# A change to a kernel

A Trainium2 kernel in Tile for eight cores. Each change is traced through the code before it is run; then its result is given, and at the end why.

## The kernel

This version passes the check below.

~~~python
import itertools
from concourse import bass, mybir
from concourse.libnrt import PhysicalAddress, get_dma_mask_from_physical, logical_to_physical_core_id
from concourse.masks import make_identity
BF = mybir.dt.bfloat16
F32 = mybir.dt.float32
ACT = mybir.ActivationFunctionType
ALU = mybir.AluOpType
ENG = mybir.EngineType
NEG = -(2.0**100)
def input_shard_spec():
    return {}
def kernel(tc, ins, outs):
    nc = tc.nc
    x = ins["L0_attn_x"]
    out = outs[0]
    groups = [list(range(8))]
    with (
        tc.sbuf_pool(name="const", bufs=1) as cp,
        tc.sbuf_pool(name="work", bufs=2) as wp,
        tc.psum_pool(name="ps_s", bufs=2) as ps_s,
        tc.psum_pool(name="ps_o", bufs=1) as ps_o,
        tc.psum_pool(name="ps_a", bufs=3) as ps_a,
        tc.manual_schedule(engines={ENG.PE, ENG.Activation, ENG.DVE, ENG.Pool}),
    ):
        braw = cp.tile([1, 320], BF, name="braw")
        brow = cp.tile([128, 704], BF, name="brow")
        x_sb = cp.tile([128, 5, 256], BF, name="x_sb")
        wq = cp.tile([128, 2, 256], BF, name="wq")
        wk = cp.tile([128, 2, 64], BF, name="wk")
        wv = cp.tile([128, 2, 64], BF, name="wv")
        wo = cp.tile([128, 2, 256], BF, name="wo")
        wr = cp.tile([128, 2, 256], BF, name="wr")
        wkf = cp.tile([128, 2, 256], BF, name="wkf")
        wvf = cp.tile([128, 2, 256], BF, name="wvf")
        vm = cp.tile([16, 128], BF, name="vm")
        junk = cp.tile([128, 128], BF, name="junk")
        dummy = cp.tile([128, 1], F32, name="dummy")
        ident = cp.tile([128, 128], BF, name="ident")
        row0 = cp.tile([128, 128], BF, name="row0")
        nhalf = cp.tile([128, 1], F32, name="nhalf")
        gm = cp.tile([128, 4], F32, name="gm")
        mm = cp.tile([128, 64], BF, name="mm")
        mx = cp.tile([128, 64], BF, name="mx")
        lm = cp.tile([128, 2, 128], BF, name="lm")
        lx = cp.tile([128, 2, 128], BF, name="lx")
        tbl = cp.tile([128, 2, 8], F32, name="tbl")
        core = cp.tile([128, 2], F32, name="core")
        wk2 = cp.tile([128, 2, 4, 2, 16], BF, name="wk2")
        wq2 = cp.tile([128, 2, 2, 4, 32], BF, name="wq2")
        xT = cp.tile([128, 2, 640], BF, name="xT")
        kr = cp.tile([128, 640], BF, name="kr")
        k4 = cp.tile([128, 4, 640], BF, name="k4")
        qT = cp.tile([128, 2, 514], BF, name="qT")
        vv = cp.tile([128, 9, 4, 32], BF, name="vv")
        vx = cp.tile([128, 4, 2, 4, 32], BF, name="vx")
        starts = [0, 128, 256, 384, 512, 64, 192, 320, 448]
        muc = cp.tile([128, 8], F32, name="muc")
        rl = cp.tile([128, 5, 16], F32, name="rl")
        o_sb = cp.tile([128, 5, 256], BF, name="o_sb")
        zT = cp.tile([128, 2, 514], BF, name="zT")
        z_sb = cp.tile([128, 5, 256], BF, name="z_sb")
        mine = cp.tile([128, 4, 256], BF, name="mine")
        every = cp.tile([128, 7, 4, 256], BF, name="every")
        outv = out[0].rearrange("(r t p) f -> t p r f", r=8, t=4)
        def kxn(ap):
            return ap.rearrange("(o p) n -> p o n", p=128)
        def xrows(start, n):
            return x[0, bass.ds(start, n), :].rearrange("(t p) c -> p t c", p=128)
        pid = nc.sync.partition_id()
        nc.scalar.dma_start(wk[:], kxn(ins["L0_attn_Wk"][:, :]))
        nc.scalar.dma_start(wq[:], kxn(ins["L0_attn_Wq"][:, :]))
        nc.sync.dma_start(x_sb[:, 1:3, :], xrows(pid * 512, 256))
        nc.sync.dma_start(x_sb[:, 0:1, :], xrows((pid * 512 + 3968) % 4096, 128))
        nc.sync.dma_start(x_sb[:, 3:5, :], xrows(pid * 512 + 256, 256))
        nc.sync.dma_start(wv[:], kxn(ins["L0_attn_Wv"][:, :]))
        nc.sync.dma_start(wkf[:], kxn(ins["L0_ffn_W_k"][:, :]))
        for e in range(2):
            for jj in range(2):
                nc.sync.dma_start(wo[64 * jj : 64 * jj + 64, e, :],
                                  ins["L0_attn_Wo"].rearrange("(g j e d) n -> j e g d n", g=4, j=2, e=2)[jj, e])
        nc.sync.dma_start(wr[:], kxn(ins["L0_ffn_W_r"][:, :]))
        nc.sync.dma_start(wvf[:], kxn(ins["L0_ffn_W_v"][:, :]))
        nc.gpsimd.dma_start(braw[:, 0:256], ins["L0_attn_bq"][:].unsqueeze(0))
        nc.gpsimd.dma_start(braw[:, 256:320], ins["L0_attn_bk"][:].unsqueeze(0))
        nc.vector.memset(junk[:], 0.0)
        nc.scalar.activation(dummy[:], junk[:, 0:1], ACT.Exp)
        nc.vector.memset(ident[:], 0.0)
        nc.vector.memset(mm[:], 0.0)
        nc.gpsimd.affine_select(out=ident[:], in_=ident[:], compare_op=ALU.not_equal, fill=1.0,
                                base=0, pattern=[[-1, 128]], channel_multiplier=1)
        for hf in range(2):
            rows = slice(64 * hf, 64 * hf + 64)
            nc.gpsimd.affine_select(out=mm[rows, :], in_=mm[rows, :], compare_op=ALU.is_ge, fill=NEG,
                                    base=0, pattern=[[1, 64]], channel_multiplier=-1)
        nc.vector.memset(brow[:], 0.0)
        nc.vector.memset(row0[:], 0.0)
        nc.vector.memset(row0[0:1, :], 1.0)
        nc.vector.memset(lm[:], 0.0)
        nc.vector.memset(tbl[:], 0.0)
        nc.vector.memset(tbl[:, 0, 0:1], 1.0)
        nc.vector.memset(tbl[:, 1, 1:8], 1.0)
        nc.vector.memset(nhalf[:], -0.5)
        nc.vector.memset(vv[:, :, :, 16:32], 1.0)
        nc.vector.memset(vm[:], 0.0)
        nc.vector.memset(vx[0:64, :, 1], 0.0)
        nc.vector.memset(vx[64:128, :, 0], 0.0)
        for e in range(2):
            nc.vector.tensor_copy(wk2[:, :, :, e, :], wk[:].rearrange("p o (g d) -> p o g d", g=4))
        for o in range(2):
            nc.vector.tensor_copy(wq2[:, o].rearrange("p j g r -> p g j r"),
                                  wq[:, o, :].rearrange("p (g j r) -> p g j r", g=4, j=2))
        nc.vector.tensor_copy(brow[0:1, 256:384].rearrange("a (g e d) -> a g e d", g=4, e=2),
                              braw[:, 256:320].rearrange("a (g d) -> a g d", g=4).unsqueeze(2).to_broadcast([1, 4, 2, 16]))
        nc.vector.tensor_copy(brow[0:1, 0:256].rearrange("a (j g r) -> a g j r", j=2, g=4),
                              braw[:, 0:256].rearrange("a (g j r) -> a g j r", g=4, j=2))
        ppid = nc.gpsimd.partition_id()
        nc.gpsimd.tensor_copy(core[:], tbl[:, :, bass.ds(ppid, 1)].rearrange("p a b -> p (a b)"))
        nc.gpsimd.dma_start(brow[0:1, 384:448], ins["L0_attn_bv"][:].unsqueeze(0))
        nc.gpsimd.dma_start(vm[0:2, :], ins["L0_ffn_mu_r"][:].rearrange("(o p) -> o p", p=128))
        nc.gpsimd.dma_start(vm[2:4, :], ins["L0_ffn_mu_k"][:].rearrange("(o p) -> o p", p=128))
        nc.gpsimd.dma_start(brow[0:1, 448:704], ins["L0_attn_bo"][:].unsqueeze(0))
        def part(shape, dtype=F32):
            return ps_a.tile([128] + shape, dtype, name="part", tag="a")
        def masks():
            for hf in range(2):
                rows = slice(64 * hf, 64 * hf + 64)
                idr = ident[rows, 64 * hf : 64 * hf + 64]
                nc.vector.tensor_copy(lm[rows, :, 64:128], idr.unsqueeze(1).to_broadcast([64, 2, 64]))
                nc.vector.tensor_copy(lx[rows].rearrange("p a (b c) -> p (a b) c", b=2),
                                      idr.unsqueeze(1).to_broadcast([64, 4, 64]))
            nc.vector.tensor_reduce(gm[:], ident[:].rearrange("p (h i d) -> p i h d", h=2, i=4), axis=mybir.AxisListType.XY,
                                    op=ALU.add)
            nc.vector.tensor_scalar(mx[:], mm[:], -1.0, NEG, op0=ALU.mult, op1=ALU.add)
            for hf in range(2):
                nc.vector.memset(lm[64 * hf : 64 * hf + 1, :, 64:128], 0.0)
                nc.vector.memset(mm[64 * hf : 64 * hf + 1, :], NEG)
            for hf in range(2):
                row = slice(64 * hf, 64 * hf + 1)
                nc.gpsimd.tensor_copy(lm[row, 1, 0:64], core[row, 0:1].to_broadcast([1, 64]))
                nc.gpsimd.tensor_copy(lx[row, 1, :].rearrange("p (b c) -> p b c", b=2)[:, :, 1:64],
                                      core[row, 0:1].unsqueeze(1).to_broadcast([1, 2, 63]))
        warm_ps = ps_o.tile([128, 2, 256], F32, name="warm_ps", tag="o")
        xtp = ps_s.tile([128, 8, 2, 128], BF, name="xtp", tag="s")
        def warm(n):
            for i in range(n):
                nc.tensor.matmul(warm_ps[:, 0, :], lhsT=junk[:], rhs=junk[:, 0:1].to_broadcast([128, 256]), start=True, stop=True)
        def columns(dst, src, n):
            pc = part([16], BF)
            nc.tensor.transpose(pc[:], src[:], ident[0:16, 0:16])
            nc.vector.tensor_copy(dst, pc[:, 0:n])
        def copy(eng, dst, src):
            if eng == "v":
                nc.vector.tensor_copy(dst, src)
            else:
                nc.scalar.copy(dst, src)
        def xt(t):
            for o in range(2):
                nc.tensor.transpose(xtp[:, t, o, :], x_sb[:, t, 128 * o : 128 * o + 128], ident[:])
        def xt_copy(t0, t1, eng):
            for t in range(t0, t1):
                copy(eng, xT[:, :, 128 * t : 128 * t + 128], xtp[:, t])
        def kproj(t0, t1, eng):
            c0, c1 = 128 * t0, 128 * t1
            pk = part([256], F32)
            for o in range(2):
                nc.tensor.matmul(pk[:, 0 : c1 - c0], lhsT=wk2[:, o].rearrange("p g e d -> p (g e d)"),
                                 rhs=xT[:, o, c0:c1], start=(o == 0), stop=False)
            nc.tensor.matmul(pk[:, 0 : c1 - c0], lhsT=brow[:, 256:384], rhs=row0[:, 0:1].to_broadcast([128, c1 - c0]), start=False, stop=True)
            copy(eng, kr[:, c0:c1], pk[:, 0 : c1 - c0])
        def kmask(t0, t1, which=range(4)):
            c0, c1 = 128 * t0, 128 * t1
            for i in which:
                nc.vector.tensor_scalar(k4[:, i, c0:c1], kr[:, c0:c1], gm[:, i : i + 1], None, op0=ALU.mult)
        def qproj(t, eng):
            n = 1 if t == 0 else 128
            q0 = 127 if t == 0 else 128 * t
            d0 = 512 if t == 0 else q0 - 128
            pq = part([2, 128], F32)
            for jj in range(2):
                for o in range(2):
                    nc.tensor.matmul(pq[:, jj, 0:n], lhsT=wq2[:, o, jj].rearrange("p g r -> p (g r)"),
                                     rhs=xT[:, o, q0 : q0 + n], start=(jj == 0 and o == 0), stop=False, skip_group_check=True)
                nc.tensor.matmul(pq[:, jj, 0:n], lhsT=brow[:, 128 * jj : 128 * jj + 128],
                                 rhs=row0[:, 0:1].to_broadcast([128, n]), start=False, stop=(jj == 1), skip_group_check=True)
            copy(eng, qT[:, :, d0 : d0 + n], pq[:, :, 0:n])
        def vproj(w0, w1):
            pv = part([4, 64], F32)
            for w in range(w0, w1):
                for o in range(2):
                    nc.tensor.matmul(pv[:, w - w0, :], lhsT=xT[:, o, starts[w] : starts[w] + 128], rhs=wv[:, o, :],
                                     start=(w == w0 and o == 0), stop=False, skip_group_check=True)
            n = w1 - w0
            nc.tensor.matmul(pv[:, 0:n, :], lhsT=row0[:, 0:128], rhs=brow[:, 384:448].unsqueeze(1).to_broadcast([128, n, 64]),
                             start=False, stop=True, skip_group_check=True)
            nc.vector.tensor_copy(vv[:, w0:w1, :, 0:16], pv[:, 0:n, :].rearrange("p w (g d) -> p w g d", g=4))
            e1 = min(w1, 4)
            if w0 < e1:
                for par in range(2):
                    q = slice(64 * par, 64 * par + 64)
                    nc.gpsimd.tensor_copy(vx[q, w0:e1, par], vv[q, w0:e1])
        def head(v, jj):
            return 4 * (v // 2) + 2 * jj + v % 2
        probs = {}
        ids = itertools.count()
        pend = {}
        def scores(p, kind, fill_n=0):
            s = ps_s.tile([128, 1024], F32, name="s", tag="s")
            if kind == 2:
                l, m = lx[:, 1 if p == 0 else 0, :], mx
            else:
                l, m = lm[:, 1 if p + kind == 0 else 0, :], mm
            for hf in list(range(2)) * (fill_n + 1):
                rows = slice(64 * hf, 64 * hf + 64)
                nc.tensor.matmul(s[:, 512 * hf : 512 * hf + 512], lhsT=l[rows],
                                 rhs=m[rows, :].unsqueeze(1).to_broadcast([64, 8, 64]),
                                 start=True, stop=False, skip_group_check=True)
            for i in range(4):
                for hf in range(2):
                    rows = slice(64 * hf, 64 * hf + 64)
                    c = 512 * hf + 128 * i
                    for par in range(2) if kind == 2 else (kind,):
                        b = 2 * p + par
                        if kind == 2:
                            dst, k0, n = s[64 * par : 64 * par + 64, c : c + 128], 64 * b, 64
                        else:
                            dst, k0, n = s[:, c : c + 128], 64 + 64 * b, 128
                        nc.tensor.matmul(dst, lhsT=k4[rows, i, k0 : k0 + n], rhs=qT[rows, :, 64 * b : 64 * b + 64],
                                         start=False, stop=(i == 3), skip_group_check=True)
            pr = wp.tile([128, 1024], BF, name=f"p{kind}", tag=f"p{kind}")
            nc.scalar.activation(pr[:], s[:], ACT.Exp, scale=0.25)
            probs[p, kind] = pr
        def pcols(g):
            c = 512 * (g // 2) + 256 * (g % 2)
            return slice(c, c + 256)
        def values(p):
            po = ps_o.tile([128, 2, 256], F32, name="po", tag="o")
            probs["o"] = po
            for par in range(2):
                win = (5 + p) if par == 0 else p + 1
                for g in range(4):
                    nc.tensor.matmul(po[32 * g : 32 * g + 32, par, :], lhsT=vv[:, win, g, :],
                                     rhs=probs[p, par][:, pcols(g)], start=(par == 0), stop=False, skip_group_check=True)
                for g in range(4):
                    nc.tensor.matmul(po[32 * g : 32 * g + 32, par, :], lhsT=vx[:, p, par, g, :],
                                     rhs=probs[p, 2][:, pcols(g)], start=False, stop=(par == 1), skip_group_check=True)
        def values_out(t, eng):
            n = 1 if t == 0 else 64
            a = 1 if t == 0 else 2
            oT = cp.tile([128, 4, 2, 64], BF, name=f"oT{next(ids)}")
            copy(eng, oT[:, :, 0:a, 0:n].rearrange("p f a q -> p a f q"),
                 probs["o"][:, 0:a, 0 : 4 * n].rearrange("p a (f q) -> p a f q", f=4))
            pend["oT", t] = oT
        def normalize(t):
            n, oT = rows_of(t), pend["oT", t]
            pt = part([16, 32], BF)
            for f in range(4):
                nc.tensor.transpose(pt[0:n, 4 * f : 4 * f + 4, :].rearrange("p g d -> p (g d)"),
                                    oT[:, f].rearrange("p a q -> p (a q)")[:, 0:n], ident[:])
            nc.vector.reciprocal(rl[0:n, t, :], pt[0:n, :, 16])
            nc.vector.tensor_tensor(o_sb[0:n, t, :].rearrange("p (h d) -> p h d", h=16), pt[0:n, :, 0:16],
                                    rl[0:n, t, :].unsqueeze(2).to_broadcast([n, 16, 16]), op=ALU.mult)
        def scores_halo():
            s = ps_s.tile([128, 2, 512], F32, name="s", tag="s")
            for i in range(4):
                for hf in range(2):
                    rows = slice(64 * hf, 64 * hf + 64)
                    nc.tensor.matmul(s[:, hf, 2 * i : 2 * i + 2], lhsT=k4[rows, i, 0:128], rhs=qT[rows, :, 512:513],
                                     start=(i == 0), stop=(i == 3), skip_group_check=True)
            ph = wp.tile([128, 2, 8], BF, name="ph", tag="ph")
            nc.scalar.activation(ph[:], s[:, :, 0:8], ACT.Exp, scale=0.25)
            probs["halo"] = ph
        def values_halo():
            ph = probs["halo"]
            po = ps_o.tile([128, 2, 256], F32, name="po", tag="o")
            probs["o"] = po
            for g in range(4):
                c = 4 * (g % 2)
                nc.tensor.matmul(po[32 * g : 32 * g + 32, 0, 0:4], lhsT=vv[:, 0, g, :], rhs=ph[:, g // 2, c : c + 4],
                                 start=True, stop=True, skip_group_check=True)
        def layernorm(dst, src, n, eng="v"):
            st = cp.tile([128, 6], F32, name=f"st{next(ids)}")
            mv = cp.tile([128, 2], F32, name=f"mv{next(ids)}")
            ve = cp.tile([128, 2], F32, name=f"ve{next(ids)}")
            nc.vector.bn_stats(st[0:n, :], src)
            nc.vector.bn_aggr(mv[0:n, :], st[0:n, :])
            nc.vector.tensor_scalar(ve[0:n, 1:2], mv[0:n, 1:2], 1e-5, None, op0=ALU.add)
            nc.gpsimd.tensor_tensor(ve[0:n, 0:1], ve[0:n, 1:2], nhalf[0:n, :], op=ALU.pow)
            if eng == "v":
                return lambda: nc.vector.tensor_scalar(dst, src, mv[0:n, 0:1], ve[0:n, 0:1], op0=ALU.subtract,
                                                       op1=ALU.mult)
            nc.vector.scalar_tensor_tensor(ve[0:n, 1:2], mv[0:n, 0:1], -1.0, ve[0:n, 0:1], op0=ALU.mult, op1=ALU.mult)
            return lambda: nc.scalar.activation(dst, src, ACT.Identity, scale=ve[0:n, 0:1], bias=ve[0:n, 1:2])
        def rows_of(t):
            return 1 if t == 0 else 128
        def o_transpose(t, eng):
            n = rows_of(t)
            pt = part([2, 128], BF)
            for o in range(2):
                nc.tensor.transpose(pt[:, o, 0:n], o_sb[0:n, t, 128 * o : 128 * o + 128], ident[0:n, 0:n])
            oT = cp.tile([128, 2, 128], BF, name=f"oTn{next(ids)}")
            copy(eng, oT[:, :, 0:n], pt[:, :, 0:n])
            pend["oTn", t] = oT
        def project_out(t):
            n, oT = rows_of(t), pend["oTn", t]
            y = part([256])
            xs = slice(127, 128) if t == 0 else slice(0, 128)
            nc.tensor.matmul(y[0:n, :], lhsT=ident[:, xs], rhs=x_sb[:, t, :], start=True, stop=False)
            nc.tensor.matmul(y[0:n, :], lhsT=row0[:, 0:n], rhs=brow[:, 448:704], start=False, stop=False)
            for o in range(2):
                nc.tensor.matmul(y[0:n, :], lhsT=oT[:, o, 0:n], rhs=wo[:, o, :], start=False, stop=(o == 1))
            pend["z", t] = layernorm(z_sb[0:n, t, :], y[0:n, :], n)
        def z_apply(t):
            pend["z", t]()
        def z_transpose(t):
            n = rows_of(t)
            pz = part([2, 128], BF)
            for o in range(2):
                nc.tensor.transpose(pz[:, o, 0:n], z_sb[0:n, t, 128 * o : 128 * o + 128], ident[0:n, 0:n])
            if t == 0:
                nc.vector.tensor_scalar(zT[:, :, 0:1], pz[:, :, 0:1], core[:, 1:2], None, op0=ALU.mult)
            else:
                nc.vector.tensor_copy(zT[:, :, 128 * t - 127 : 128 * t + 1], pz[:])
        wT = {}
        def ffn_weight(name, eng):
            w = {"r": wr, "k": wkf, "v": wvf}[name]
            pw = part([2, 256], BF)
            for co in range(2):
                for do in range(2):
                    nc.tensor.transpose(pw[:, co, 128 * do : 128 * do + 128],
                                        w[:, do, 128 * co : 128 * co + 128], ident[:])
            wt = cp.tile([128, 2, 256], BF, name=f"w{name}T")
            if name == "v":
                if eng == "v":
                    nc.vector.tensor_scalar(wt[:], pw[:], 0.5, None, op0=ALU.mult)
                else:
                    nc.scalar.activation(wt[:], pw[:], ACT.Copy, scale=0.5)
            else:
                copy(eng, wt[:], pw[:])
            wT[name] = wt
        def ffn_scale(name, s, eng):
            ws = cp.tile([128, 2, 256], BF, name=f"w{name}T{s}")
            for co in range(2):
                c = 4 * s + (0 if name == "r" else 2) + co
                eng.tensor_scalar(ws[:, co, :], wT[name][:, co, :], muc[:, c : c + 1], None, op0=ALU.mult)
            wT[name, s] = ws
        def zs(t, s, o):
            c = 128 * t - 127 - s
            return zT[:, o, c : c + 128]
        def ffn_k(t):
            pk = part([2, 128], F32)
            for m in range(2):
                for s in range(2):
                    for o in range(2):
                        nc.tensor.matmul(pk[:, m, :], lhsT=wT["k", s][:, o, 128 * m : 128 * m + 128], rhs=zs(t, s, o),
                                         start=(m == 0 and s == 0 and o == 0), stop=(m == 1 and s == 1 and o == 1),
                                         skip_group_check=True)
            kl = cp.tile([128, 2, 128], BF, name=f"kl{next(ids)}")
            nc.scalar.activation(kl[:], pk[:], ACT.Relu)
            ka = cp.tile([128, 2, 128], BF, name=f"ka{next(ids)}")
            nc.vector.tensor_tensor(ka[:], kl[:], kl[:], op=ALU.mult)
            pend["ka", t] = ka
        def ffn_r(t):
            pr = part([256], F32)
            for s in range(2):
                for o in range(2):
                    nc.tensor.matmul(pr[:], lhsT=zs(t, s, o), rhs=wT["r", s][:, o, :],
                                     start=(s == 0 and o == 0), stop=(s == 1 and o == 1))
            th = cp.tile([128, 256], F32, name=f"th{next(ids)}")
            nc.scalar.activation(th[:], pr[:], ACT.Tanh, scale=0.5)
            pend["th", t] = th
        def ffn_v(t):
            ka = pend["ka", t]
            pv = part([256], F32)
            for m in range(2):
                nc.tensor.matmul(pv[:], lhsT=ka[:, m, :], rhs=wT["v"][:, m, :], start=(m == 0), stop=(m == 1))
            gt = cp.tile([128, 256], F32, name=f"gt{next(ids)}")
            nc.vector.scalar_tensor_tensor(gt[:], pend["th", t][:], 1.0, pv[:], op0=ALU.add, op1=ALU.mult)
            u = cp.tile([128, 256], F32, name=f"u{next(ids)}")
            (nc.gpsimd if t < 4 else nc.vector).tensor_tensor(u[:], gt[:], z_sb[:, t, :], op=ALU.add)
            pend["out", t] = layernorm(mine[:, t - 1, :], u[:], 128)
        def out_apply(t):
            pend["out", t]()
        def send(cc, t):
            for arm in tc.SwitchCoreId([ENG.Pool, ENG.SP], n=256):
                rank = arm.logical % 8
                if rank:
                    dst = logical_to_physical_core_id(arm.logical - rank, arm.node_id_4, trn_type="TRN2")
                    pa = PhysicalAddress.from_phys(dst, node_id=arm.node_id_4)
                    cc.remote_dma(every[:, rank - 1, t, :], mine[:, t, :], remote_sem=cc.sems[t], pid=pa.pnc,
                                  routing_id=pa.rid, dma_engine_mask=get_dma_mask_from_physical(arm.pa.phys, dst))
                else:
                    if t == 0:
                        cc.wait_entry_barrier(synchronizes=[every[:]])
                    inc = 0
                    for r in range(1, 8):
                        src = logical_to_physical_core_id(arm.logical + r, arm.node_id_4, trn_type="TRN2")
                        inc += bin(get_dma_mask_from_physical(src, arm.pa.phys)).count("1")
                    cc.wait_inc(cc.sems[t], inc, acquire=[every[:, :, t, :]])
                    nc.sync.dma_start(outv[t][:, 0, :], mine[:, t, :])
                    nc.sync.dma_start(outv[t][:, 1:8, :], every[:, :, t, :])
        warm(15)
        xt(1)
        xt_copy(1, 2, "v")
        xt(0)
        warm(1)
        xt_copy(0, 1, "s")
        masks()
        warm(2)
        xt(2)
        xt(3)
        xt(4)
        kproj(0, 2, "s")
        qproj(1, "v")
        kmask(0, 2)
        xt_copy(2, 3, "s")
        xt_copy(3, 4, "s")
        xt_copy(4, 5, "s")
        warm(4)
        scores(0, 0)
        kproj(2, 4, "v")
        qproj(2, "v")
        kmask(2, 4)
        scores(0, 1)
        vproj(0, 2)
        vproj(5, 6)
        scores(0, 2)
        columns(muc[:, 0:4], vm, 4)
        nc.vector.tensor_scalar(muc[:, 4:8], muc[:, 0:4], -1.0, 1.0, op0=ALU.mult, op1=ALU.add)
        ffn_weight("r", "v")
        scores(1, 0)
        values(0)
        values_out(1, "v")
        qproj(0, "v")
        ffn_scale("r", 0, nc.gpsimd)
        vproj(2, 3)
        vproj(6, 7)
        normalize(1)
        scores(1, 1)
        kproj(4, 5, "v")
        qproj(3, "v")
        kmask(4, 5)
        o_transpose(1, "s")
        scores(1, 2)
        project_out(1)
        vproj(3, 5)
        vproj(7, 9)
        ffn_scale("r", 1, nc.vector)
        scores(2, 0)
        values(1)
        values_out(2, "v")
        z_apply(1)
        scores_halo()
        qproj(4, "v")
        normalize(2)
        scores(2, 1)
        z_transpose(1)
        values_halo()
        values_out(0, "s")
        ffn_weight("k", "v")
        o_transpose(2, "s")
        normalize(0)
        scores(2, 2)
        project_out(2)
        ffn_scale("k", 0, nc.vector)
        o_transpose(0, "s")
        scores(3, 0)
        values(2)
        values_out(3, "v")
        project_out(0)
        ffn_scale("k", 1, nc.vector)
        z_apply(2)
        normalize(3)
        scores(3, 1)
        z_transpose(2)
        ffn_weight("v", "s")
        z_apply(0)
        o_transpose(3, "s")
        scores(3, 2)
        z_transpose(0)
        project_out(3)
        ffn_k(2)
        ffn_k(1)
        values(3)
        values_out(4, "v")
        ffn_r(1)
        ffn_v(1)
        normalize(4)
        z_apply(3)
        ffn_r(2)
        o_transpose(4, "s")
        z_transpose(3)
        with tc.collective(replica_groups=groups, shared_outs=[every[:]], sems=4) as cc:
            ffn_v(2)
            project_out(4)
            out_apply(1)
            send(cc, 0)
            ffn_k(3)
            ffn_r(3)
            z_apply(4)
            out_apply(2)
            ffn_v(3)
            send(cc, 1)
            z_transpose(4)
            ffn_k(4)
            ffn_r(4)
            out_apply(3)
            ffn_v(4)
            send(cc, 2)
            out_apply(4)
            send(cc, 3)
~~~

## The check

Each version is built for the chip and then run in the instruction-level simulator with its race detector on. The run must end, and the outputs must be finite and agree with the reference within bounds. A version can fail by a data race, a semaphore race, a deadlock, NaN or inf, wrong values, a read of memory that it has not written, or a refusal by the build. The simulator fills memory that was never written with NaN and refuses most reads of bytes that still belong to an earlier tile. Tile gives a tile its slot at its first write; tiles of one tag take their slots in the order in which the code first writes them, while other ready work may be reordered; a deadlock over slots is found when the kernel is built.

## Change 1, to the kernel above

~~~diff
--- before.py
+++ after.py
@@ -24,15 +24,19 @@
         tc.manual_schedule(engines={ENG.PE, ENG.Activation, ENG.DVE, ENG.Pool}),
     ):
         braw = cp.tile([1, 320], BF, name="braw")
-        brow = cp.tile([128, 704], BF, name="brow")
+        brow = cp.tile([128, 384], BF, name="brow")
         x_sb = cp.tile([128, 5, 256], BF, name="x_sb")
         wq = cp.tile([128, 2, 256], BF, name="wq")
         wk = cp.tile([128, 2, 64], BF, name="wk")
         wv = cp.tile([128, 2, 64], BF, name="wv")
         wo = cp.tile([128, 2, 256], BF, name="wo")
-        wr = cp.tile([128, 2, 256], BF, name="wr")
-        wkf = cp.tile([128, 2, 256], BF, name="wkf")
-        wvf = cp.tile([128, 2, 256], BF, name="wvf")
+        wrT = cp.tile([128, 2, 256], BF, name="wrT")
+        wkT = cp.tile([128, 2, 256], BF, name="wkT")
+        wvT = cp.tile([128, 2, 256], BF, name="wvT")
+        bv = cp.tile([128, 64], BF, name="bv")
+        bo = cp.tile([128, 256], BF, name="bo")
+        xb = cp.tile([128, 5, 256], F32, name="xb")
+        cols = cp.tile([128, 3], F32, name="cols")
         vm = cp.tile([16, 128], BF, name="vm")
         junk = cp.tile([128, 128], BF, name="junk")
         dummy = cp.tile([128, 1], F32, name="dummy")
@@ -70,17 +74,20 @@
         pid = nc.sync.partition_id()
         nc.scalar.dma_start(wk[:], kxn(ins["L0_attn_Wk"][:, :]))
         nc.scalar.dma_start(wq[:], kxn(ins["L0_attn_Wq"][:, :]))
-        nc.sync.dma_start(x_sb[:, 1:3, :], xrows(pid * 512, 256))
-        nc.sync.dma_start(x_sb[:, 0:1, :], xrows((pid * 512 + 3968) % 4096, 128))
-        nc.sync.dma_start(x_sb[:, 3:5, :], xrows(pid * 512 + 256, 256))
-        nc.sync.dma_start(wv[:], kxn(ins["L0_attn_Wv"][:, :]))
-        nc.sync.dma_start(wkf[:], kxn(ins["L0_ffn_W_k"][:, :]))
+        nc.sync.dma_start_transpose(xT[:, :, 128:384], x[0, bass.ds(pid * 512, 256), :])
+        nc.sync.dma_start_transpose(xT[:, :, 0:128], x[0, bass.ds((pid * 512 + 3968) % 4096, 128), :])
+        nc.sync.dma_start_transpose(xT[:, :, 384:640], x[0, bass.ds(pid * 512 + 256, 256), :])
+        nc.scalar.dma_start(wv[:], kxn(ins["L0_attn_Wv"][:, :]))
+        nc.scalar.dma_start(bv[:], ins["L0_attn_bv"][:].partition_broadcast(128))
+        nc.sync.dma_start(x_sb[:, 1:5, :], xrows(pid * 512, 512))
+        nc.sync.dma_start(x_sb[0:1, 0, :], x[0, bass.ds((pid * 512 + 4095) % 4096, 1), :])
         for e in range(2):
             for jj in range(2):
                 nc.sync.dma_start(wo[64 * jj : 64 * jj + 64, e, :],
                                   ins["L0_attn_Wo"].rearrange("(g j e d) n -> j e g d n", g=4, j=2, e=2)[jj, e])
-        nc.sync.dma_start(wr[:], kxn(ins["L0_ffn_W_r"][:, :]))
-        nc.sync.dma_start(wvf[:], kxn(ins["L0_ffn_W_v"][:, :]))
+        nc.sync.dma_start_transpose(wkT[:], ins["L0_ffn_W_k"][:, :])
+        nc.sync.dma_start_transpose(wrT[:], ins["L0_ffn_W_r"][:, :])
+        nc.sync.dma_start_transpose(wvT[:], ins["L0_ffn_W_v"][:, :])
         nc.gpsimd.dma_start(braw[:, 0:256], ins["L0_attn_bq"][:].unsqueeze(0))
         nc.gpsimd.dma_start(braw[:, 256:320], ins["L0_attn_bk"][:].unsqueeze(0))
         nc.vector.memset(junk[:], 0.0)
@@ -116,10 +123,9 @@
                               braw[:, 0:256].rearrange("a (g j r) -> a g j r", g=4, j=2))
         ppid = nc.gpsimd.partition_id()
         nc.gpsimd.tensor_copy(core[:], tbl[:, :, bass.ds(ppid, 1)].rearrange("p a b -> p (a b)"))
-        nc.gpsimd.dma_start(brow[0:1, 384:448], ins["L0_attn_bv"][:].unsqueeze(0))
+        nc.gpsimd.dma_start(bo[:], ins["L0_attn_bo"][:].partition_broadcast(128))
         nc.gpsimd.dma_start(vm[0:2, :], ins["L0_ffn_mu_r"][:].rearrange("(o p) -> o p", p=128))
         nc.gpsimd.dma_start(vm[2:4, :], ins["L0_ffn_mu_k"][:].rearrange("(o p) -> o p", p=128))
-        nc.gpsimd.dma_start(brow[0:1, 448:704], ins["L0_attn_bo"][:].unsqueeze(0))
         def part(shape, dtype=F32):
             return ps_a.tile([128] + shape, dtype, name="part", tag="a")
         def masks():
@@ -141,7 +147,7 @@
                 nc.gpsimd.tensor_copy(lx[row, 1, :].rearrange("p (b c) -> p b c", b=2)[:, :, 1:64],
                                       core[row, 0:1].unsqueeze(1).to_broadcast([1, 2, 63]))
         warm_ps = ps_o.tile([128, 2, 256], F32, name="warm_ps", tag="o")
-        xtp = ps_s.tile([128, 8, 2, 128], BF, name="xtp", tag="s")
+        warm_ps = ps_o.tile([128, 2, 256], F32, name="warm_ps", tag="o")
         def warm(n):
             for i in range(n):
                 nc.tensor.matmul(warm_ps[:, 0, :], lhsT=junk[:], rhs=junk[:, 0:1].to_broadcast([128, 256]), start=True, stop=True)
@@ -154,24 +160,24 @@
                 nc.vector.tensor_copy(dst, src)
             else:
                 nc.scalar.copy(dst, src)
-        def xt(t):
-            for o in range(2):
-                nc.tensor.transpose(xtp[:, t, o, :], x_sb[:, t, 128 * o : 128 * o + 128], ident[:])
-        def xt_copy(t0, t1, eng):
-            for t in range(t0, t1):
-                copy(eng, xT[:, :, 128 * t : 128 * t + 128], xtp[:, t])
         def kproj(t0, t1, eng):
             c0, c1 = 128 * t0, 128 * t1
             pk = part([256], F32)
             for o in range(2):
                 nc.tensor.matmul(pk[:, 0 : c1 - c0], lhsT=wk2[:, o].rearrange("p g e d -> p (g e d)"),
-                                 rhs=xT[:, o, c0:c1], start=(o == 0), stop=False)
-            nc.tensor.matmul(pk[:, 0 : c1 - c0], lhsT=brow[:, 256:384], rhs=row0[:, 0:1].to_broadcast([128, c1 - c0]), start=False, stop=True)
+                                 rhs=xT[:, o, c0:c1], start=(o == 0), stop=(o == 1))
             copy(eng, kr[:, c0:c1], pk[:, 0 : c1 - c0])
+        def bias_columns():
+            pc = part([3])
+            for i in range(3):
+                nc.tensor.matmul(pc[:, i : i + 1], lhsT=brow[:, 128 * i : 128 * i + 128], rhs=row0[:, 0:1],
+                                 start=(i == 0), stop=(i == 2), skip_group_check=True)
+            nc.vector.tensor_copy(cols[:], pc[:])
         def kmask(t0, t1, which=range(4)):
             c0, c1 = 128 * t0, 128 * t1
             for i in which:
-                nc.vector.tensor_scalar(k4[:, i, c0:c1], kr[:, c0:c1], gm[:, i : i + 1], None, op0=ALU.mult)
+                nc.vector.tensor_scalar(k4[:, i, c0:c1], kr[:, c0:c1], cols[:, 2:3], gm[:, i : i + 1], op0=ALU.add,
+                                        op1=ALU.mult)
         def qproj(t, eng):
             n = 1 if t == 0 else 128
             q0 = 127 if t == 0 else 128 * t
@@ -180,20 +186,23 @@
             for jj in range(2):
                 for o in range(2):
                     nc.tensor.matmul(pq[:, jj, 0:n], lhsT=wq2[:, o, jj].rearrange("p g r -> p (g r)"),
-                                     rhs=xT[:, o, q0 : q0 + n], start=(jj == 0 and o == 0), stop=False, skip_group_check=True)
-                nc.tensor.matmul(pq[:, jj, 0:n], lhsT=brow[:, 128 * jj : 128 * jj + 128],
-                                 rhs=row0[:, 0:1].to_broadcast([128, n]), start=False, stop=(jj == 1), skip_group_check=True)
-            copy(eng, qT[:, :, d0 : d0 + n], pq[:, :, 0:n])
+                                     rhs=xT[:, o, q0 : q0 + n], start=(jj == 0 and o == 0), stop=(jj == 1 and o == 1),
+                                     skip_group_check=True)
+            for jj in range(2):
+                if eng == "v":
+                    nc.vector.tensor_scalar(qT[:, jj, d0 : d0 + n], pq[:, jj, 0:n], cols[:, jj : jj + 1], None, op0=ALU.add)
+                else:
+                    nc.scalar.activation(qT[:, jj, d0 : d0 + n], pq[:, jj, 0:n], ACT.Identity, bias=cols[:, jj : jj + 1])
         def vproj(w0, w1):
             pv = part([4, 64], F32)
             for w in range(w0, w1):
                 for o in range(2):
                     nc.tensor.matmul(pv[:, w - w0, :], lhsT=xT[:, o, starts[w] : starts[w] + 128], rhs=wv[:, o, :],
-                                     start=(w == w0 and o == 0), stop=False, skip_group_check=True)
+                                     start=(w == w0 and o == 0), stop=(w == w1 - 1 and o == 1), skip_group_check=True)
             n = w1 - w0
-            nc.tensor.matmul(pv[:, 0:n, :], lhsT=row0[:, 0:128], rhs=brow[:, 384:448].unsqueeze(1).to_broadcast([128, n, 64]),
-                             start=False, stop=True, skip_group_check=True)
-            nc.vector.tensor_copy(vv[:, w0:w1, :, 0:16], pv[:, 0:n, :].rearrange("p w (g d) -> p w g d", g=4))
+            nc.vector.tensor_tensor(vv[:, w0:w1, :, 0:16], pv[:, 0:n, :].rearrange("p w (g d) -> p w g d", g=4),
+                                    bv[:].rearrange("p (g d) -> p g d", g=4).unsqueeze(1).to_broadcast([128, n, 4, 16]),
+                                    op=ALU.add)
             e1 = min(w1, 4)
             if w0 < e1:
                 for par in range(2):
@@ -210,11 +219,14 @@
                 l, m = lx[:, 1 if p == 0 else 0, :], mx
             else:
                 l, m = lm[:, 1 if p + kind == 0 else 0, :], mm
-            for hf in list(range(2)) * (fill_n + 1):
-                rows = slice(64 * hf, 64 * hf + 64)
-                nc.tensor.matmul(s[:, 512 * hf : 512 * hf + 512], lhsT=l[rows],
-                                 rhs=m[rows, :].unsqueeze(1).to_broadcast([64, 8, 64]),
-                                 start=True, stop=False, skip_group_check=True)
+            for _ in range(fill_n + 1):
+                for hf in range(2):
+                    rows = slice(64 * hf, 64 * hf + 64)
+                    for par in range(2) if kind == 2 else (None,):
+                        c = slice(0, 128) if par is None else slice(64 * par, 64 * par + 64)
+                        nc.tensor.matmul(s[c, 512 * hf : 512 * hf + 512], lhsT=l[rows, c],
+                                         rhs=m[rows, :].unsqueeze(1).to_broadcast([64, 8, 64]),
+                                         start=True, stop=False, skip_group_check=True)
             for i in range(4):
                 for hf in range(2):
                     rows = slice(64 * hf, 64 * hf + 64)
@@ -304,12 +316,14 @@
         def project_out(t):
             n, oT = rows_of(t), pend["oTn", t]
             y = part([256])
-            xs = slice(127, 128) if t == 0 else slice(0, 128)
-            nc.tensor.matmul(y[0:n, :], lhsT=ident[:, xs], rhs=x_sb[:, t, :], start=True, stop=False)
-            nc.tensor.matmul(y[0:n, :], lhsT=row0[:, 0:n], rhs=brow[:, 448:704], start=False, stop=False)
             for o in range(2):
-                nc.tensor.matmul(y[0:n, :], lhsT=oT[:, o, 0:n], rhs=wo[:, o, :], start=False, stop=(o == 1))
-            pend["z", t] = layernorm(z_sb[0:n, t, :], y[0:n, :], n)
+                nc.tensor.matmul(y[0:n, :], lhsT=oT[:, o, 0:n], rhs=wo[:, o, :], start=(o == 0), stop=(o == 1))
+            ys = cp.tile([128, 256], F32, name=f"ys{t}")
+            nc.vector.tensor_tensor(ys[0:n, :], y[0:n, :], xb[0:n, t, :], op=ALU.add)
+            pend["z", t] = layernorm(z_sb[0:n, t, :], ys[0:n, :], n)
+        def residual(t):
+            n = rows_of(t)
+            nc.gpsimd.tensor_tensor(xb[0:n, t, :], x_sb[0:n, t, :], bo[0:n, :], op=ALU.add)
         def z_apply(t):
             pend["z", t]()
         def z_transpose(t):
@@ -320,29 +334,13 @@
             if t == 0:
                 nc.vector.tensor_scalar(zT[:, :, 0:1], pz[:, :, 0:1], core[:, 1:2], None, op0=ALU.mult)
             else:
-                nc.vector.tensor_copy(zT[:, :, 128 * t - 127 : 128 * t + 1], pz[:])
+                nc.scalar.copy(zT[:, :, 128 * t - 127 : 128 * t + 1], pz[:])
         wT = {}
-        def ffn_weight(name, eng):
-            w = {"r": wr, "k": wkf, "v": wvf}[name]
-            pw = part([2, 256], BF)
-            for co in range(2):
-                for do in range(2):
-                    nc.tensor.transpose(pw[:, co, 128 * do : 128 * do + 128],
-                                        w[:, do, 128 * co : 128 * co + 128], ident[:])
-            wt = cp.tile([128, 2, 256], BF, name=f"w{name}T")
-            if name == "v":
-                if eng == "v":
-                    nc.vector.tensor_scalar(wt[:], pw[:], 0.5, None, op0=ALU.mult)
-                else:
-                    nc.scalar.activation(wt[:], pw[:], ACT.Copy, scale=0.5)
-            else:
-                copy(eng, wt[:], pw[:])
-            wT[name] = wt
         def ffn_scale(name, s, eng):
             ws = cp.tile([128, 2, 256], BF, name=f"w{name}T{s}")
             for co in range(2):
                 c = 4 * s + (0 if name == "r" else 2) + co
-                eng.tensor_scalar(ws[:, co, :], wT[name][:, co, :], muc[:, c : c + 1], None, op0=ALU.mult)
+                eng.tensor_scalar(ws[:, co, :], (wrT if name == "r" else wkT)[:, co, :], muc[:, c : c + 1], None, op0=ALU.mult)
             wT[name, s] = ws
         def zs(t, s, o):
             c = 128 * t - 127 - s
@@ -356,7 +354,7 @@
                                          start=(m == 0 and s == 0 and o == 0), stop=(m == 1 and s == 1 and o == 1),
                                          skip_group_check=True)
             kl = cp.tile([128, 2, 128], BF, name=f"kl{next(ids)}")
-            nc.scalar.activation(kl[:], pk[:], ACT.Relu)
+            nc.scalar.activation(kl[:], pk[:], ACT.Relu, scale=0.5**0.5)
             ka = cp.tile([128, 2, 128], BF, name=f"ka{next(ids)}")
             nc.vector.tensor_tensor(ka[:], kl[:], kl[:], op=ALU.mult)
             pend["ka", t] = ka
@@ -373,7 +371,7 @@
             ka = pend["ka", t]
             pv = part([256], F32)
             for m in range(2):
-                nc.tensor.matmul(pv[:], lhsT=ka[:, m, :], rhs=wT["v"][:, m, :], start=(m == 0), stop=(m == 1))
+                nc.tensor.matmul(pv[:], lhsT=ka[:, m, :], rhs=wvT[:, m, :], start=(m == 0), stop=(m == 1))
             gt = cp.tile([128, 256], F32, name=f"gt{next(ids)}")
             nc.vector.scalar_tensor_tensor(gt[:], pend["th", t][:], 1.0, pv[:], op0=ALU.add, op1=ALU.mult)
             u = cp.tile([128, 256], F32, name=f"u{next(ids)}")
@@ -400,98 +398,86 @@
                     nc.sync.dma_start(outv[t][:, 0, :], mine[:, t, :])
                     nc.sync.dma_start(outv[t][:, 1:8, :], every[:, :, t, :])
         warm(15)
-        xt(1)
-        xt_copy(1, 2, "v")
-        xt(0)
-        warm(1)
-        xt_copy(0, 1, "s")
         masks()
-        warm(2)
-        xt(2)
-        xt(3)
-        xt(4)
-        kproj(0, 2, "s")
-        qproj(1, "v")
-        kmask(0, 2)
-        xt_copy(2, 3, "s")
-        xt_copy(3, 4, "s")
-        xt_copy(4, 5, "s")
-        warm(4)
+        bias_columns()
+        kproj(1, 3, "v")
+        qproj(1, "s")
+        warm(3)
+        kmask(1, 3)
+        scores(0, 1)
+        kproj(0, 1, "v")
+        vproj(1, 2)
+        kmask(0, 1)
         scores(0, 0)
-        kproj(2, 4, "v")
         qproj(2, "v")
-        kmask(2, 4)
-        scores(0, 1)
-        vproj(0, 2)
+        vproj(0, 1)
         vproj(5, 6)
         scores(0, 2)
         columns(muc[:, 0:4], vm, 4)
         nc.vector.tensor_scalar(muc[:, 4:8], muc[:, 0:4], -1.0, 1.0, op0=ALU.mult, op1=ALU.add)
-        ffn_weight("r", "v")
+        for t in range(5):
+            residual(t)
+        scores(1, 1)
+        values(0)
+        values_out(1, "s")
+        vproj(2, 3)
+        kproj(3, 5, "v")
+        normalize(1)
         scores(1, 0)
-        values(0)
-        values_out(1, "v")
         qproj(0, "v")
-        ffn_scale("r", 0, nc.gpsimd)
-        vproj(2, 3)
-        vproj(6, 7)
-        normalize(1)
-        scores(1, 1)
-        kproj(4, 5, "v")
         qproj(3, "v")
-        kmask(4, 5)
+        kmask(3, 5)
         o_transpose(1, "s")
         scores(1, 2)
         project_out(1)
+        vproj(6, 9)
         vproj(3, 5)
-        vproj(7, 9)
-        ffn_scale("r", 1, nc.vector)
-        scores(2, 0)
+        ffn_scale("k", 0, nc.vector)
+        scores(2, 1)
         values(1)
-        values_out(2, "v")
+        values_out(2, "s")
         z_apply(1)
         scores_halo()
         qproj(4, "v")
         normalize(2)
-        scores(2, 1)
+        ffn_scale("k", 1, nc.vector)
+        scores(2, 0)
         z_transpose(1)
         values_halo()
         values_out(0, "s")
-        ffn_weight("k", "v")
         o_transpose(2, "s")
         normalize(0)
+        ffn_scale("r", 0, nc.vector)
         scores(2, 2)
         project_out(2)
-        ffn_scale("k", 0, nc.vector)
         o_transpose(0, "s")
-        scores(3, 0)
+        ffn_scale("r", 1, nc.vector)
+        scores(3, 1)
         values(2)
-        values_out(3, "v")
+        values_out(3, "s")
         project_out(0)
-        ffn_scale("k", 1, nc.vector)
         z_apply(2)
         normalize(3)
-        scores(3, 1)
-        z_transpose(2)
-        ffn_weight("v", "s")
+        scores(3, 0)
         z_apply(0)
         o_transpose(3, "s")
+        z_transpose(2)
         scores(3, 2)
         z_transpose(0)
         project_out(3)
+        ffn_k(1)
         ffn_k(2)
-        ffn_k(1)
+        ffn_r(1)
         values(3)
-        values_out(4, "v")
-        ffn_r(1)
+        values_out(4, "s")
         ffn_v(1)
+        ffn_r(2)
         normalize(4)
         z_apply(3)
-        ffn_r(2)
+        ffn_v(2)
         o_transpose(4, "s")
         z_transpose(3)
         with tc.collective(replica_groups=groups, shared_outs=[every[:]], sems=4) as cc:
-            ffn_v(2)
             project_out(4)
             out_apply(1)
             send(cc, 0)
~~~

### Trace

Step 1. Hunks in order.
- Tiles: `brow` shrinks to 384 columns. `wr`, `wkf` and `wvf` become `wrT`, `wkT` and `wvT`. `bv`, `bo`, `xb` and `cols` are new.
- Loads: three `dma_start_transpose` into `xT` and three into the weights, all on SP. `wv` and `bv` go to the ACT queue. `x_sb` slot 0 gets one row.
- `bo` is broadcast on Pool; the two bias-row loads go.
- `xtp` goes and a second `warm_ps` line appears, tag "o".
- `xt`/`xt_copy` go, `bias_columns` arrives, `qproj` and `vproj` take their bias at evacuation, and the bias of `kproj` is added in `kmask`.
- `scores` splits its mask matmul for kind 2.
- `project_out` adds `xb` on DVE into `ys`; `residual` is new on Pool.
- `z_transpose` evacuates on ACT. `ffn_weight` goes; `ffn_scale` and `ffn_v` read the new weights, and the Relu in `ffn_k` gets a scale.
- The schedule is reordered.

Step 2. Transposed loads. `xT[:, :, 128:384]` is [128, 2, 256], from 256 rows by 256 columns. The consumer needs xT[p, o, n] = x[n, 128o+p]. The three loads cover 128:384, 0:128 and 384:640, so all 640 columns are written. For weights, the old path gave wt[p, co, 128do+q] = W[128do+q, 128co+p], the same form as one transpose with its columns split into blocks of 128. Is it legal? The Trainium skill's DMA page asks for an SP or ACT issuer, an SBUF destination, 2-byte elements and a partition multiple of 16. The old SP loads went without a cast into BF tiles, so the sources have 2 bytes. The block order `dma_start_transpose` gives a three-dim destination is not in the printed lines, nor is its handling of a register offset; those remain a residual risk.

Step 3. Can two transposes corrupt each other? The same page names a stream as the transposes issued from one engine; all six are on `nc.sync`, one stream. Remote writes are the other danger. The sends depend on `mine`, which depends on every one of the transposed tensors through `ffn_v`, so a core's own sends follow its transposes. Tile also serializes a core's transposes against its own remote sends; the arrivals from other cores are not traced here.

Step 4. Bias broadcasts. `bv` moves from a Pool load, which could cast, to `nc.scalar.dma_start`, which may not. If the bias had 4 bytes in DRAM the build would refuse. The weights and x on SP have 2 bytes; the bias dtype is not printed. A mixture looks unlikely but is not closed. `bo` stays on Pool and is safe either way.

Step 5. `warm_ps` twice. The first tile is never written, so it never takes the only "o" slot. `warm` closes over the second. `warm(3)` comes before `values(0)`, whose `po` then takes the slot. PSUM: "s" 2×2 banks, "o" 1, "a" 3, total 8.

Step 6. `bias_columns`: columns 0, 1, 2 of one bank, `start` only at i=0. That clears the bank's bits, so i=1 and i=2 overwrite their own columns. `brow` row 0 holds bq in 0:256 and bk in 256:384, other rows zero, and `row0[:, 0:1]` is one in partition 0. Hence `cols[:, i]` is the per-partition bias, as the removed matmuls added. No read of `brow` past 384 remains. `kmask` has two pointer scalars, both F32, so they share one dtype, as the engine requires. `qproj`'s ACT branch takes an SBUF F32 bias.

Step 7. `vproj`: one PSUM input `pv`, one SBUF input `bv`; the broadcast is [128, n, 4, 16], three free dims. n is 1, 2 or 3 (`vproj(6, 9)`), inside `pv`'s four. Start falls on the first matmul, and later windows use disjoint columns whose bits are clear.

Step 8. Kind-2 mask. par 0 writes partitions 0:64, par 1 writes 64:128, bank hf, each with `start=True`. Would the second start erase the first? The Trainium skill's PSUM page limits clearing to the bank and the written quadrants: 0–1 and 2–3. They do not overlap. Bank hf is used by row tile hf alone, so no two row tiles meet in one bank.

Step 9. Key and query coverage in the new order.
- scores(0,1): b=1, keys 128:256, from `kmask(1, 3)`; queries 64:128, from `qproj(1)`.
- scores(0,0): keys 64:192, after `kmask(0, 1)`. scores(0,2): keys 0:128.
- scores(1,1): keys 256:384, queries 192:256 from `qproj(2)`. scores(1,0): 192:320.
- scores(2,1): b=5, keys 384:512, after `kmask(3, 5)`; queries from `qproj(3)`.
- scores(3,1): keys 512:640, queries 448:512 from `qproj(4)`.
- Halo: query 512 from `qproj(0)`, keys 0:128.
Every read has an earlier writer.

Step 10. Values. p=0 uses windows 5 and 1; p=1 uses 6 and 2; p=2 uses 7 and 3; p=3 uses 8 and 4. `vproj(1, 2)`, `(0, 1)`, `(5, 6)`, `(2, 3)`, `(6, 9)`, `(3, 5)` write them all before `values`. `vx` windows 0 to 3 come from the same calls: `vproj(3, 5)` has e1=4 and copies window 3.

Step 11. Residual. `x_sb[0:1, 0, :]` is row pid·512+4095 mod 4096, the row formerly selected by `xs=127:128`. `residual(0)` reads only 0:1, and `bo[0:1]` is loaded. `xb` is written for all five t before `project_out(1)`. Pool touches SBUF only. In `project_out`, `y` is a lone PSUM input, and `start=(o == 0)` replaces the removed opener.

Step 12. FFN. Relu with scale √0.5, squared, gives half the square; that replaces the 0.5 formerly on `wv`. `ffn_scale` reads `wrT`/`wkT`, and `muc` is complete before it. Both k scales precede `ffn_k(1)`, both r scales `ffn_r(1)`. `ffn_k(1)` reads zT columns 0:129, from `z_transpose(0)` and `(1)`; `ffn_k(2)` adds `z_transpose(2)`. All precede.

Step 13. Slots and order. Each "a" tile is read straight after its matmuls; `y` is now released earlier, since the deferred `z_apply` reads `ys`. Probability tags have two slots: scores(2,1) needs the slot of p=0, freed by `values(0)`; scores(3,1) that of p=1, freed by `values(1)`. `probs["o"]` is consumed by the next `values_out` each time. Every dependency points backward in program order, so no cycle arises. SBUF growth is about 10 KiB, small.

Step 14. Weighing: no fault followed to a failure. The riskiest new access is the transposed load into `xT`; its coverage closes by the three destinations, its block order only by presumption. Next come the `bv` dtype and builder support for the dynamic source, either of which would be a refusal. A pass is the expected result.

Verdict before the run: it passes the check (chance of passing: 75 in 100).

### Result

The version passed the check.

## Why change 1 passed

A near version read memory that it had not written, or went out of bounds:

~~~text
concourse.bass_interp.WorkerFailure: Worker process crashed during simulation: 1 (exit code 1), 2 (exit code 1), 3 (exit code 1), 4 (exit code 1), 5 (exit code 1), 6 (exit code 1), 7 (exit code 1), 8 (exit code 1)
Worker 1 raised RuntimeError: Attempt to read data for sbuf tensor gm_131 (id: 26) accessed memory that's uninitialized
(The other workers' errors are in this exception's `raised`, and on stderr.)
~~~

From that version to this one:

~~~diff
--- before.py
+++ after.py
@@ -399,4 +399,5 @@
                     nc.sync.dma_start(outv[t][:, 1:8, :], every[:, :, t, :])
         warm(15)
+        masks()
         bias_columns()
         kproj(1, 3, "v")
@@ -404,5 +405,4 @@
         warm(3)
         kmask(1, 3)
-        masks()
         scores(0, 1)
         kproj(0, 1, "v")
~~~

The easiest place to break was the order of `masks()` against the first `kmask`. The change rewrites `kmask` to take `gm[:, i : i + 1]` as its second pointer scalar and moves its first call to `kmask(1, 3)`. `gm` has one writer, the `tensor_reduce(gm[:], ident[:]...)` inside `masks()`. In the passing version `masks()` stands right after `warm(15)`, ahead of `bias_columns()` and `kmask(1, 3)`, so the four columns exist when DVE reads them.

The near version differs only in that `masks()` stood after `kmask(1, 3)`. Its run stopped with "sbuf tensor gm_131 ... uninitialized". The message names the tensor but not the instruction; the reader can only be `kmask(1, 3)`, since `kmask` alone reads `gm` and no other call of it stands ahead of `masks()`. The rule is in the code and the message: DVE is listed in `manual_schedule`, and a read written before its only write was run on bytes nobody had written. Dependencies follow the written order, so no wait brings a later write forward.

Other new reads have writers too: `cols` from `bias_columns()`, `xb` from the `residual` loop ahead of `project_out(1)`, and `xT` from three loads covering 0:128, 128:384 and 384:640.

The trace in hindsight. The forecast was right, but the trace never looked for the writer of `gm`. Step 6 checked `gm` for dtype only. Step 9 is true but incomplete: "Every read has an earlier writer" closes keys, queries and the halo, yet names neither `gm` nor `masks()`; the statement holds in this version only because `masks()` precedes `kmask(1, 3)`. Step 12 misnames the tile that carried the 0.5: it was not `wv`, which belongs to the attention, but the transposed `wvf` that `ffn_weight("v", "s")` made. Step 13's account of the slots holds, but its "about 10 KiB" counts only the added tiles; less the columns cut from `brow` and the three tiles that `ffn_weight` made, the growth is nearer 7 KiB per partition. Steps 2 and 4 rested on unprinted facts: the block order and dynamic source of the transposed load, and the `bv` dtype. The pass settles these for build and simulator; the chip is not run.

To carry over. When a change reorders the calls of a hand-scheduled kernel, list for every helper each constant tile it reads, small scalar columns such as `gm` included, and find its writer above the first call.
